# A change to a kernel

A Trainium2 kernel in Tile. Each change is traced through the code before it is run; then its result is given, and at the end why.

## The inputs

From the reference program:

~~~python
kernel_name = 'mk_conv_attn_hybrid_d2_conv_nchw384_2a8d00'
~~~

The reference program's inputs, by name, type and shape:

~~~text
x: float32 [8, 384, 32, 32]
L0_conv_qkv_w: float32 [384, 1152]
L0_conv_qkv_b: float32 [1152]
L0_conv_proj_w: float32 [384, 384]
L0_conv_proj_b: float32 [384]
L0_conv_mlp_w1: float32 [2, 192]
L0_conv_mlp_b1: float32 [192]
L0_conv_mlp_w2: float32 [192, 8]
L0_conv_mlp_b2: float32 [8]
L1_attn_qkv_w: float32 [1152, 384]
L1_attn_proj_w: float32 [384, 384]
L1_attn_proj_b: float32 [384]
L1_ffn_W1: float32 [1536, 384]
L1_ffn_b1: float32 [1536]
L1_ffn_W2: float32 [384, 1536]
L1_ffn_b2: float32 [384]
~~~

## The kernel

This version passes the check below. Parts that the changes do not touch are left out, as marked.

~~~python
from contextlib import ExitStack
import concourse.bass as bass
import concourse.tile as tile
from concourse import bass_isa, mybir
from concourse._compat import with_exitstack
from concourse.bass import ts
from concourse.masks import make_identity
F32 = mybir.dt.float32
AF = mybir.ActivationFunctionType
ALU = mybir.AluOpType
AX = mybir.AxisListType
PSUM = bass.MemoryType.PSUM
DRAM = bass.MemoryType.DRAM
P = 128
B, C, IH, IW = 8, 384, 32, 32
N = IH * IW
KC = C // P
MT = N // P
HALF = 512
NH = N // HALF
H0, D0 = 8, 48
S0 = 64
NP0 = H0 // 2
HID = 192
HC = HID // 2
RW = 2 * IW - 1
NREL = RW * RW
QROWS = P // IW
GW = 2 * IH - QROWS
GROUPS = 32
H1, D1 = 6, 64
NP1 = H1 // 2
FF = 4 * C
FC = FF // P
NG = 5
QB = 128.0
QEPS = 1e-5
QTOP = QB - QEPS
LAG = 2
def _pipeline(units, first, second):
    held = []
    for u in units:
        held.append((u, first(u)))
        if len(held) > LAG:
# ... lines 45 to 55 stand in the diff
        nc.vector.memset(gn_eps, 1e-5)
        gmat = const.tile([P, KC, C], F32, tag="gmat", name="gmat")
        nc.sync.dma_start(gmat, ins["gmat"].rearrange("(k p) c -> p k c", p=P))
        wqk = const.tile([P, KC, 2, H0, S0], F32, tag="wqk", name="wqk")
        wv = const.tile([P, KC, C], F32, tag="wv", name="wv")
        bqk = const.tile([P, 2, NP0], F32, tag="bqk", name="bqk")
        bv = const.tile([P, C], F32, tag="bv", name="bv")
        wp = const.tile([P, NP0, C], F32, tag="wp", name="wp")
        bp = const.tile([P, KC], F32, tag="bp", name="bp")
        nc.gpsimd.memset(wqk, 0.0)
        nc.gpsimd.memset(bqk, 0.0)
        nc.gpsimd.memset(wp, 0.0)
        qkv_w, qkv_b = ins["L0_conv_qkv_w"], ins["L0_conv_qkv_b"]
        for k in range(KC):
            for s in range(2):
                nc.sync.dma_start(
                    wqk[:, k, s, :, 0:D0],
                    qkv_w[ts(k, P), ts(s, C)].rearrange("p (h d) -> p h d", d=D0),
                )
        nc.sync.dma_start(wv, qkv_w[:, 2 * C : 3 * C].rearrange("(k p) c -> p k c", p=P))
        nc.sync.dma_start(bv, qkv_b[2 * C : 3 * C].partition_broadcast(P))
        for h in range(H0):
            rows = slice((h % 2) * S0, (h % 2) * S0 + D0)
            for s in range(2):
                at = s * C + h * D0
                nc.sync.dma_start(bqk[rows, s, h // 2 : h // 2 + 1], qkv_b[at : at + D0].unsqueeze(1))
            nc.sync.dma_start(wp[rows, h // 2, :], ins["L0_conv_proj_w"][ts(h, D0), :])
        with nc.allow_non_contiguous_dma(reason="a bias, once"):
# ... lines 84 to 133 stand in the diff
                nc.vector.tensor_scalar(
                    xn[:, k, :], xt[:, k, :], gmean[:, k : k + 1], rstd[:, k : k + 1],
                    ALU.subtract, ALU.mult,
# ... lines 137 to 143 stand in the diff
                        start=(k == 0), stop=(k == KC - 1),
                    )
                nc.vector.tensor_add(
                    v[:, mt, :, 0:D0],
                    pv[:, 0:C].rearrange("p (h d) -> p h d", d=D0),
# ... lines 149 to 158 stand in the diff
                            wqk[:, k, s, 2 * pair : 2 * pair + 2, :].rearrange("p h d -> p (h d)"),
                            xn[:, k, ts(h, HALF)],
                            start=(k == 0), stop=(k == KC - 1),
                        )
                    bias = bqk[:, s, pair : pair + 1]
                    if s == 0:
                        nc.vector.tensor_scalar(
                            qk[:, s, ts(h, HALF)], pq, bias, D0**-0.5, ALU.add, ALU.mult
                        )
                    else:
# ... lines 169 to 178 stand in the diff
                if pair not in qks:
# ... lines 180 to 186 stand in the diff
                    nc.tensor.matmul(
                        s[:, ts(m, HALF)], qk[rows, 0, ts(t, P)], qk[rows, 1, ts(m, HALF)],
                        start=True, stop=True,
                    )
                e = sp.tile([P, N], F32, tag="e", name="e" + name)
                mx = small.tile([P, 1], F32, tag="mx", name="mx" + name)
                w0 = GW - IH - QROWS * t
                nc.vector.tensor_tensor_reduce(
                    out=e, in0=s, in1=grow[:, h, w0 : w0 + IH, :].rearrange("p w c -> p (w c)"),
                    scale=1.0, scalar=-3.4e38, op0=ALU.add, op1=ALU.max, accum_out=mx,
                )
                nmx = small.tile([P, 1], F32, tag="nmx", name="nmx" + name)
                nc.vector.tensor_scalar_mul(nmx, mx, -1.0)
                den = small.tile([P, 1], F32, tag="den", name="den" + name)
                nc.scalar.activation(e, e, AF.Exp, bias=nmx, accum_out=den)
                rden = small.tile([P, 1], F32, tag="rden", name="rden" + name)
                nc.vector.reciprocal(rden, den)
                nc.gpsimd.tensor_scalar(e, e, rden, 1.0, ALU.mult, ALU.mult)
                return e
            def weigh(u, e):
                pair, q2, j, i = u
# ... lines 208 to 218 stand in the diff
                        nc.scalar.copy(pt[:, 0:4, i, :], tp)
                    else:
                        nc.vector.tensor_copy(pt[:, 4:8, i, :], tp)
# ... lines 222 to 228 stand in the diff
                        start=(m == 0), stop=(m == MT - 1),
                    )
                nc.scalar.copy(oT[rows, pair, ts(q2, 2 * P)], po[rows, 0 : 2 * P])
            units = [
                (pair, q2, j, i)
                for pair in range(NP0) for q2 in range(MT // 2) for j in range(2) for i in range(2)
            ]
# ... lines 236 to 242 stand in the diff
                            start=(k == 0), stop=(k == NP0 - 1),
# ... lines 244 to 256 stand in the diff
        once = ctx.enter_context(tc.tile_pool(name="r_once", bufs=1))
        pool = ctx.enter_context(tc.tile_pool(name="r_pool", bufs=2))
        psum = ctx.enter_context(tc.tile_pool(name="r_psum", bufs=2, space=PSUM))
        dram = ctx.enter_context(tc.tile_pool(name="r_dram", bufs=1, space=DRAM))
        rel = once.tile([2, NREL], F32, tag="rel", name="rel")
        w1 = once.tile([2, HID], F32, tag="w1", name="w1")
        b1 = once.tile([HC, 2], F32, tag="b1", name="b1")
        w2 = once.tile([HC, 2, H0], F32, tag="w2", name="w2")
        b2 = once.tile([H0, 1], F32, tag="b2", name="b2")
        nc.sync.dma_start(rel, ins["rel"])
        nc.sync.dma_start(w1, ins["L0_conv_mlp_w1"])
        with nc.allow_non_contiguous_dma(reason="a bias, once"):
            nc.sync.dma_start(b1, ins["L0_conv_mlp_b1"].rearrange("(k p) -> p k", p=HC))
        nc.sync.dma_start(w2, ins["L0_conv_mlp_w2"].rearrange("(k p) h -> p k h", p=HC))
        nc.sync.dma_start(b2, ins["L0_conv_mlp_b2"].unsqueeze(1))
        table = once.tile([H0, NREL], F32, tag="table", name="table")
        for at in range(0, NREL, HALF):
            n = min(HALF, NREL - at)
            hid = pool.tile([HC, 2, HALF], F32, tag="hid", name=f"hid{at}")
            for k in range(2):
                ph = psum.tile([HC, HALF], F32, tag="ph", name=f"ph{at}_{k}")
                nc.tensor.matmul(
                    ph[:, :n], w1[:, ts(k, HC)], rel[:, at : at + n], start=True, stop=True
                )
                nc.scalar.activation(hid[:, k, :n], ph[:, :n], AF.Gelu, bias=b1[:, k : k + 1])
            pb = psum.tile([H0, HALF], F32, tag="pb", name=f"pb{at}")
            for k in range(2):
                nc.tensor.matmul(
                    pb[:, :n], w2[:, k, :], hid[:, k, :n], start=(k == 0), stop=(k == 1)
                )
            nc.vector.tensor_scalar_add(table[:, at : at + n], pb[:, :n], b2)
        flat = dram.tile([H0, NREL], F32, tag="flat", name="flat")
        nc.sync.dma_start(flat, table)
        run = (GW - 1) * RW + IW
        for h in range(H0):
            wide = pool.tile([P, GW, RW], F32, tag="wide", name=f"wide{h}")
            src = flat[h : h + 1, :]
            for dy in range(QROWS):
                nc.sync.dma_start(
                    wide[ts(dy, IW)].rearrange("p w c -> p (w c)")[:, :run],
                    bass.AP(src.tensor, src.offset + dy * RW, [[1, IW], [1, run]]),
                )
            last = wide[:, GW - 1, IW - 1 : IW]
            nc.vector.tensor_copy(
                grow[:, h], bass.AP(last.tensor, last.offset, [last.ap[0], [-RW, GW], [-1, IW]])
            )
def _layer1(tc, ins, x1, out):
    nc = tc.nc
    with ExitStack() as ctx:
        const = ctx.enter_context(tc.tile_pool(name="b_const", bufs=1))
        def chunked(name, cols):
            t = const.tile([P, ins[name].shape[0] // P, cols], F32, tag=name, name=name)
            nc.sync.dma_start(t, ins[name].rearrange("(k p) c -> p k c", p=P))
            return t
        def per_partition(name):
            n = ins[name].shape[0] // P
            t = const.tile([P, n], F32, tag=name, name=name)
            with nc.allow_non_contiguous_dma(reason="a bias, once"):
                nc.sync.dma_start(t, ins[name].rearrange("(k p) -> p k", p=P))
            return t
        wqkv = chunked("L1_attn_qkv_wT", 3 * C)
        wp = chunked("L1_attn_proj_wT", C)
        w1 = chunked("L1_ffn_W1T", FF)
        w2 = chunked("L1_ffn_W2T", C)
        bp = per_partition("L1_attn_proj_b")
        b1 = per_partition("L1_ffn_b1")
        b2 = per_partition("L1_ffn_b2")
        eps = const.tile([P, 1], F32, tag="eps", name="eps")
        nc.vector.memset(eps, 1e-5)
        ones = const.tile([P, P], F32, tag="ones", name="ones")
        nc.vector.memset(ones, 1.0)
        cmean = const.tile([P, P], F32, tag="cmean", name="cmean")
        nc.vector.memset(cmean, 1.0 / C)
        hmean = const.tile([P, P], F32, tag="hmean", name="hmean")
        hvar = const.tile([P, P], F32, tag="hvar", name="hvar")
        for t, n in ((hmean, D1), (hvar, D1 - 1)):
            nc.vector.memset(t, 0.0)
            for j in range(2):
                nc.vector.memset(t[ts(j, D1), ts(j, D1)], 1.0 / n)
        v = const.tile([P, MT, C], F32, tag="v", name="v")
        ps = ctx.enter_context(tc.tile_pool(name="b_ps", bufs=4, space=PSUM))
        def mm(name):
            return ps.tile([P, HALF], F32, tag="p", name=name)
        def mm2(name):
            return ps.tile([P, NH, HALF], F32, tag="p", name=name)
        with tc.tile_pool(name="b_sign", bufs=1) as sign_pool:
            _sign_weights(nc, sign_pool, mm, ones, w1, FF, "w1")
            _sign_weights(nc, sign_pool, mm, ones, w2, C, "w2")
        xp = ctx.enter_context(tc.tile_pool(name="b_x", bufs=2))
        one = ctx.enter_context(tc.tile_pool(name="b_one", bufs=1))
        work = ctx.enter_context(tc.tile_pool(name="b_work", bufs=18))
        tmp = ctx.enter_context(tc.tile_pool(name="b_tmp", bufs=3))
        small = ctx.enter_context(tc.tile_pool(name="b_small", bufs=2))
        def load(b):
            t = xp.tile([P, KC, N], F32, tag="x", name=f"bx{b}")
            nc.sync.dma_start(t, x1[b].rearrange("(k p) n -> p k n", p=P))
            return t
        def normalise(name, srcs, dsts, mean_w, var_w, bias):
            pm = mm("m" + name)
# ... lines 356 to 359 left out
            pv = mm("v" + name)
# ... lines 361 to 364 left out
            sd = tmp.tile([P, HALF], F32, tag="sd", name="sd" + name, bufs=2)
# ... lines 366 to 376 left out
        def attention(b, xt, tn):
            qk = {}
            for pair in range(NP1):
                for s in range(2):
                    t = work.tile([P, N], F32, tag="w", name=f"qk{b}_{pair}_{s}")
                    qk[pair, s] = t
                    for h in range(NH):
                        pq = mm(f"pq{b}_{pair}_{s}_{h}")
# ... lines 385 to 394 left out
            for mt in range(MT):
                pv = mm(f"pv{b}_{mt}")
# ... lines 397 to 402 left out
            oT = one.tile([P, KC, N], F32, tag="o", name=f"oT{b}")
            acc, total, last = {}, {}, []
            def product(*args, **flags):
                made = nc.tensor.matmul(*args, **flags)
                if last:
                    tc.add_manual_dep(
# ... lines 409 to 412 left out
                        reason="the order of the array's shapes",
                    )
                last.append(made.ins)
            def scores(u):
                pair, mt = u
                s = [mm2(f"s{b}_{pair}_{mt}_{j}") for j in range(2)]
                for h in range(NH):
                    for j in range(2):
                        rows = ts(j, D1)
                        product(
                            s[j][:, h], qk[pair, 1][rows, ts(mt, P)], qk[pair, 0][rows, ts(h, HALF)],
                            start=True, stop=True,
                        )
                es = []
                for j in range(2):
                    e = work.tile([P, N], F32, tag="w", name=f"e{b}_{pair}_{mt}_{j}")
                    nc.scalar.activation(
                        e, s[j].rearrange("p h q -> p (h q)"), AF.Exp, scale=D1**-0.5
                    )
                    es.append(e)
                    if mt == 0:
                        total[pair, j] = e
                    elif mt == 1:
                        t = work.tile([P, N], F32, tag="w", name=f"t{b}_{pair}_{j}")
                        nc.vector.tensor_add(t, total[pair, j], e)
                        total[pair, j] = t
                    else:
                        nc.vector.tensor_add(total[pair, j], total[pair, j], e)
                return es
            def weigh(u, es):
                pair, mt = u
                if mt == 0:
                    acc[pair] = mm2(f"o{b}_{pair}")
                po = acc[pair]
                for h in range(NH):
                    for j in range(2):
                        at = pair * P + j * D1
                        product(
                            po[ts(j, D1), h], v[:, mt, at : at + D1], es[j][:, ts(h, HALF)],
                            start=(mt == 0), stop=(mt == MT - 1),
                        )
                if mt == MT - 1:
                    sums = mm2(f"sum{b}_{pair}")
                    for h in range(NH):
                        for j in range(2):
                            product(
                                sums[ts(j, D1), h], ones[:, 0:D1], total[pair, j][:, ts(h, HALF)],
                                start=True, stop=True,
                            )
                    r = work.tile([P, N], F32, tag="w", name=f"r{b}_{pair}")
                    nc.vector.reciprocal(r, sums.rearrange("p h q -> p (h q)"))
                    nc.vector.tensor_mul(oT[:, pair], po.rearrange("p h q -> p (h q)"), r)
            units = [(pair, mt) for pair in range(NP1) for mt in range(MT)]
            _pipeline(units, scores, weigh)
            for h in range(NH):
                for m in range(KC):
                    pp = mm(f"pp{b}_{h}_{m}")
# ... lines 470 to 474 left out
                    xs = xt[:, m, ts(h, HALF)]
                    nc.vector.scalar_tensor_tensor(xs, pp, bp[:, m : m + 1], xs, ALU.add, ALU.add)
        def quant_scale(name, parts):
            mine = small.tile([P, 1], F32, tag="qm", name="qm" + name)
            nc.vector.tensor_reduce(mine, parts, AX.X, ALU.max)
            top = small.tile([P, 1], F32, tag="qt", name="qt" + name)
            nc.gpsimd.partition_all_reduce(top, mine, P, bass_isa.ReduceOp.max)
            nc.vector.tensor_scalar_add(top, top, QEPS)
            nc.vector.reciprocal(top, top)
            nc.vector.tensor_scalar_mul(top, top, QB)
            return top
        def linear(name, w, bias, srcs, dsts):
            n = len(dsts)
            parts = small.tile([P, n * NH], F32, tag="parts" + str(n), name="parts" + name)
            for m in range(n):
                for h in range(NH):
                    py = mm(f"py{name}_{m}_{h}")
                    for k, s in enumerate(srcs):
                        nc.tensor.matmul(
                            py, w[:, k, ts(m, P)], s[:, ts(h, HALF)],
                            start=(k == 0), stop=(k == len(srcs) - 1),
                        )
                    d = dsts[m][:, ts(h, HALF)]
                    nc.scalar.activation(d, py, AF.Identity, bias=bias[:, m : m + 1])
                    at = m * NH + h
                    nc.vector.tensor_reduce(
                        parts[:, at : at + 1], d, AX.X, ALU.max, apply_absolute_value=True
                    )
            return parts
        def feed_forward(b, xt, tn):
            y1 = [work.tile([P, N], F32, tag="w", name=f"y1_{b}_{m}") for m in range(FC)]
            parts = linear(f"1_{b}", w1, b1, [tn[:, k] for k in range(KC)], y1)
            r = quant_scale(f"1_{b}", parts)
            for y in y1:
                nc.vector.tensor_scalar(y, y, r, QTOP, ALU.mult, ALU.min)
                nc.gpsimd.tensor_scalar_max(y, y, -QTOP)
                nc.scalar.activation(y, y, AF.Gelu)
            y2 = one.tile([P, KC, N], F32, tag="o", name=f"y2_{b}")
            outs = [y2[:, k] for k in range(KC)]
            parts = linear(f"2_{b}", w2, b2, y1, outs)
            r = quant_scale(f"2_{b}", parts)
            for k in range(KC):
                nc.vector.tensor_scalar(outs[k], outs[k], r, QTOP, ALU.mult, ALU.min)
                nc.vector.scalar_tensor_tensor(
                    xt[:, k], outs[k], -QTOP, xt[:, k], ALU.max, ALU.add
                )
        ahead = load(0)
        for b in range(B):
            xt = ahead
            if b + 1 < B:
                ahead = load(b + 1)
            tn = one.tile([P, KC, N], F32, tag="tn", name=f"tn{b}")
            layer_norm(f"a{b}", xt, tn)
            attention(b, xt, tn)
            if b < NG * (B // NG):
                assert B // NG == 1
                tn = one.tile([P, KC, N], F32, tag="tn", name=f"un{b}")
                layer_norm(f"f{b}", xt, tn)
                feed_forward(b, xt, tn)
            nc.sync.dma_start(out[b].rearrange("(k p) h w -> p k (h w)", p=P), xt)
def _sign_weights(nc, pool, mm, ones, w, n_out, name):
    chunks = w.shape[1]
    size = n_out // NG
    sums = pool.tile([P, NG], F32, tag="sums", name="sums" + name)
    for g in range(NG):
        nc.vector.tensor_reduce(sums[:, g : g + 1], w[:, :, ts(g, size)], AX.XY, ALU.add)
    pm = mm("mean" + name)
    nc.tensor.matmul(pm[:, 0:NG], ones, sums, start=True, stop=True)
    mean = pool.tile([P, NG], F32, tag="mean", name="mean" + name)
    nc.vector.tensor_scalar_mul(mean, pm[:, 0:NG], 1.0 / (size * chunks * P))
    s = pool.tile([P, chunks, n_out], F32, tag="s", name="s" + name)
    for g in range(NG):
        z = w[:, :, ts(g, size)]
        nc.vector.tensor_scalar(z, z, mean[:, g : g + 1], None, ALU.subtract)
    nc.vector.memset(w[:, :, NG * size :], 0.0)
    nc.scalar.activation(s, w, AF.Sign)
    nc.vector.tensor_sub(s, s, w)
    nc.vector.tensor_add(w, w, s)
# ... lines 553 to 560 stand in the diff
    "L0_conv_mlp_b1", "L0_conv_mlp_w2", "L0_conv_mlp_b2", "L1_attn_proj_b", "L1_ffn_b1", "L1_ffn_b2",
]
_TRANSPOSED = ["L1_attn_qkv_w", "L1_attn_proj_w", "L1_ffn_W1", "L1_ffn_W2"]
def _constants(np):
    axis = np.arange(-(IH - 1), IH, dtype=np.float32) / np.float32(IH - 1)
    rel = np.stack([np.repeat(axis, RW), np.tile(axis, RW)])
    group = np.arange(C) // (C // GROUPS)
    gmat = np.where(group[:, None] == group[None, :], np.float32(GROUPS / C), np.float32(0))
    return {"rel": rel.astype(np.float32), "gmat": gmat.astype(np.float32)}
def kernel(**inputs):
    import numpy as _np
    import concourse.bacc as _bacc
    import concourse.tile as _tile
    from concourse import mybir as _mybir
    from concourse.bass_utils import run_bass_kernel_spmd as _run
    given = {name: _np.ascontiguousarray(inputs[name]) for name in _AS_IS}
    for name in _TRANSPOSED:
        given[name + "T"] = _np.ascontiguousarray(_np.asarray(inputs[name]).T)
    given.update(_constants(_np))
    nc = _bacc.Bacc("TRN2", target_bir_lowering=False, num_devices=1)
    arrays, args = {}, {}
    for name, a in given.items():
        arrays[f"in_{name}_dram"] = a
        args[name] = nc.dram_tensor(
            f"in_{name}_dram", a.shape, _mybir.dt.from_np(a.dtype), kind="ExternalInput"
        ).ap()
    out = nc.dram_tensor("out_0_dram", (B, C, IH, IW), F32, kind="ExternalOutput").ap()
    with _tile.TileContext(nc) as tc:
        tile_conv_attn_hybrid(tc, args, out)
    r = _run(nc, [arrays], core_ids=[0])
    return r.results[0]["out_0_dram"]
~~~

## The check

Each version is built for the chip and then run in the instruction-level simulator with its race detector on. The run must end, and the outputs must be finite and agree with the reference within bounds. A version can fail by a data race, a semaphore race, a deadlock, NaN or inf, wrong values, a read of memory that it has not written, or a refusal by the build. The simulator fills memory that was never written with NaN and refuses most reads of bytes that still belong to an earlier tile. Tile gives a tile its slot at its first write; tiles of one tag take their slots in the order in which the code first writes them, while other ready work may be reordered; a deadlock over slots is found when the kernel is built.

## Change 1, to the kernel above

~~~diff
--- before.py
+++ after.py
@@ -45,11 +45,299 @@
             second(*held.pop(0))
     for h in held:
         second(*h)
-def _layer0(tc, ins, x1):
+def _layer0(tc, ins, x1, flag):
     nc = tc.nc
     x = ins["x"]
     with ExitStack() as ctx:
         const = ctx.enter_context(tc.tile_pool(name="a_const", bufs=1))
+        xp = ctx.enter_context(tc.tile_pool(name="a_x", bufs=1))
+        qkp = ctx.enter_context(tc.tile_pool(name="a_qk", bufs=NP0))
+        ep = ctx.enter_context(tc.tile_pool(name="a_e", bufs=9))
+        small = ctx.enter_context(tc.tile_pool(name="a_small", bufs=2))
+        dram = ctx.enter_context(tc.tile_pool(name="a_dram", bufs=2, space=DRAM))
+        ps = ctx.enter_context(tc.tile_pool(name="a_ps", bufs=4, space=PSUM))
+        def mm2(name):
+            return ps.tile([P, NH, HALF], F32, tag="p", name=name)
+        def etile(name, shape=(P, N)):
+            return ep.tile(list(shape), F32, tag="e", name=name)
+        def flat2(t):
+            return t.rearrange("p h q -> p (h q)")
+        gn_eps = const.tile([GROUPS, 1], F32, tag="gn_eps", name="gn_eps")
+        nc.vector.memset(gn_eps, 1e-5)
+        w1 = const.tile([2, HID], F32, tag="w1", name="w1")
+        b1 = const.tile([HC, 2], F32, tag="b1", name="b1")
+        w2 = const.tile([HC, 2, H0], F32, tag="w2", name="w2")
+        b2 = const.tile([H0, 1], F32, tag="b2", name="b2")
+        nc.scalar.dma_start(w1, ins["L0_conv_mlp_w1"])
+        with nc.allow_non_contiguous_dma(reason="a bias, once"):
+            nc.scalar.dma_start(b1, ins["L0_conv_mlp_b1"].rearrange("(k p) -> p k", p=HC))
+        nc.scalar.dma_start(w2, ins["L0_conv_mlp_w2"].rearrange("(k p) h -> p k h", p=HC))
+        nc.scalar.dma_start(b2, ins["L0_conv_mlp_b2"].unsqueeze(1))
+        table = dram.tile([H0, NREL], F32, tag="table", name="table", bufs=1)
+        def load(b):
+            t = xp.tile([P, KC, N], F32, tag="xn", name=f"xn{b}")
+            nc.sync.dma_start(t, x[b].rearrange("(k p) h w -> p k (h w)", p=P))
+            return t
+        first = load(0)
+        SP = S0 - D0
+        wqk = const.tile([P, KC, 2, H0, S0], F32, tag="wqk", name="wqk")
+        wv = const.tile([P, KC, C], F32, tag="wv", name="wv")
+        bqk = const.tile([P, 2, NP0], F32, tag="bqk", name="bqk")
+        bv = const.tile([P, C], F32, tag="bv", name="bv")
+        wp = const.tile([P, NP0, C], F32, tag="wp", name="wp")
+        bp = const.tile([P, KC], F32, tag="bp", name="bp")
+        nc.vector.memset(wqk, 0.0)
+        nc.gpsimd.memset(bqk, 0.0)
+        nc.gpsimd.memset(wp, 0.0)
+        qkv_w, qkv_b = ins["L0_conv_qkv_w"], ins["L0_conv_qkv_b"]
+        for k in range(KC):
+            for s in range(2):
+                nc.sync.dma_start(
+                    wqk[:, k, s, :, 0:D0],
+                    qkv_w[ts(k, P), ts(s, C)].rearrange("p (h d) -> p h d", d=D0),
+                )
+        nc.scalar.dma_start(wv, qkv_w[:, 2 * C : 3 * C].rearrange("(k p) c -> p k c", p=P))
+        nc.scalar.dma_start(bv, qkv_b[2 * C : 3 * C].partition_broadcast(P))
+        for h in range(H0):
+            at = (h % 2) * S0
+            for s in range(2):
+                of = s * C + h * D0
+                nc.scalar.dma_start(
+                    bqk[at : at + D0, s, h // 2 : h // 2 + 1], qkv_b[of : of + D0].unsqueeze(1)
+                )
+            nc.scalar.dma_start(
+                wp[at + SP : at + S0, h // 2, :], ins["L0_conv_proj_w"][ts(h, D0), :]
+            )
+        with nc.allow_non_contiguous_dma(reason="a bias, once"):
+            nc.scalar.dma_start(bp, ins["L0_conv_proj_b"].rearrange("(k p) -> p k", p=P))
+        v = const.tile([P, MT, H0, S0], F32, tag="v", name="v")
+        nc.gpsimd.memset(v, 1.0)
+        oT = const.tile([P, NP0, N], F32, tag="oT", name="oT")
+        sums = const.tile([P, B, NP0, 2 * N // P], F32, tag="sums", name="sums")
+        grow = const.tile([P, H0, GW, IW], F32, tag="grow", name="grow")
+        WR = GW // 4
+        def bias_table():
+            for at in range(0, NREL, HALF):
+                n = min(HALF, NREL - at)
+                rel = etile(f"rel{at}", (2, HALF))
+                nc.sync.dma_start(rel[:, :n], ins["rel"][:, at : at + n])
+                hid = etile(f"hid{at}", (HC, 2, HALF))
+                ph = mm2(f"ph{at}")
+                for k in range(2):
+                    nc.tensor.matmul(
+                        ph[0:HC, k, :n], w1[:, ts(k, HC)], rel[:, :n], start=True, stop=True
+                    )
+                for k in range(2):
+                    nc.scalar.activation(
+                        hid[:, k, :n], ph[0:HC, k, :n], AF.Gelu, bias=b1[:, k : k + 1]
+                    )
+                pb = mm2(f"pb{at}")
+                for k in range(2):
+                    nc.tensor.matmul(
+                        pb[0:H0, 0, :n], w2[:, k, :], hid[:, k, :n], start=(k == 0), stop=(k == 1)
+                    )
+                part = etile(f"part{at}", (H0, HALF))
+                nc.vector.tensor_scalar_add(part[:, :n], pb[0:H0, 0, :n], b2)
+                nc.sync.dma_start(table[:, at : at + n], part[:, :n])
+        def grow_part(h, c):
+            run = (WR - 1) * RW + IW
+            wide = etile(f"wide{h}_{c}", (P, WR, RW))
+            for dy in range(QROWS):
+                src = table[h : h + 1, :]
+                at = src.offset + (WR * c + QROWS - 1 - dy) * RW + IW - 1
+                nc.sync.dma_start(
+                    wide[ts(dy, IW)].rearrange("p w c -> p (w c)")[:, :run],
+                    bass.AP(src.tensor, at, [[-1, IW], [1, run]]),
+                )
+            if c % 2 == 0:
+                nc.scalar.copy(grow[:, h, ts(c, WR), :], wide[:, :, 0:IW])
+            else:
+                nc.vector.tensor_copy(grow[:, h, ts(c, WR), :], wide[:, :, 0:IW])
+        def group_norm(b, xn):
+            stats = small.tile([P, KC, NH, 6], F32, tag="gst", name=f"gst{b}")
+            for k in range(KC):
+                for h in range(NH):
+                    nc.vector.bn_stats(stats[:, k, h, :], xn[:, k, ts(h, HALF)])
+            there = dram.tile([C, NH * 6], F32, tag="there", name=f"there{b}")
+            back = dram.tile([C, 2], F32, tag="back", name=f"back{b}")
+            gs = small.tile([GROUPS, C // GROUPS * NH, 6], F32, tag="gs", name=f"gs{b}")
+            mv = small.tile([GROUPS, 2], F32, tag="gmv", name=f"gmv{b}")
+            of = small.tile([GROUPS, C // GROUPS, 2], F32, tag="gof", name=f"gof{b}")
+            sc = small.tile([P, KC, 2], F32, tag="gsc", name=f"gsc{b}")
+            with nc.allow_non_contiguous_dma(reason="statistics"):
+                nc.sync.dma_start(
+                    there.rearrange("(k p) s -> p k s", p=P), stats.rearrange("p k h s -> p k (h s)")
+                )
+                nc.sync.dma_start(
+                    gs.rearrange("g n s -> g (n s)"),
+                    there.rearrange("(g r) s -> g (r s)", g=GROUPS),
+                )
+            nc.vector.bn_aggr(mv, gs)
+            nc.scalar.activation(mv[:, 1:2], mv[:, 1:2], AF.Sqrt, bias=gn_eps)
+            nc.vector.reciprocal(mv[:, 1:2], mv[:, 1:2])
+            nc.vector.tensor_scalar(
+                mv[:, 0:1], mv[:, 0:1], mv[:, 1:2], -1.0, ALU.mult, ALU.mult
+            )
+            nc.vector.tensor_copy(of, mv.unsqueeze(1).to_broadcast([GROUPS, C // GROUPS, 2]))
+            with nc.allow_non_contiguous_dma(reason="statistics"):
+                nc.sync.dma_start(
+                    back.rearrange("(g r) s -> g (r s)", g=GROUPS), of.rearrange("g r s -> g (r s)")
+                )
+                nc.sync.dma_start(sc, back.rearrange("(k p) s -> p k s", p=P))
+            for k in range(KC):
+                nc.gpsimd.tensor_scalar(
+                    xn[:, k, :], xn[:, k, :], sc[:, k, 1:2], sc[:, k, 0:1], ALU.mult, ALU.add
+                )
+        def project_qk(b, xn):
+            qk = {}
+            for pair in range(NP0):
+                t = qkp.tile([P, 2, N], F32, tag="qk", name=f"qk{b}_{pair}")
+                qk[pair] = t
+                for s in range(2):
+                    pq = mm2(f"pq{b}_{pair}_{s}")
+                    for k in range(KC):
+                        for h in range(NH):
+                            nc.tensor.matmul(
+                                pq[:, h],
+                                wqk[:, k, s, 2 * pair : 2 * pair + 2, :].rearrange("p h d -> p (h d)"),
+                                xn[:, k, ts(h, HALF)],
+                                start=(k == 0), stop=(k == KC - 1),
+                            )
+                    bias = bqk[:, s, pair : pair + 1]
+                    if s == 0:
+                        nc.vector.tensor_scalar(
+                            t[:, s], flat2(pq), bias, D0**-0.5, ALU.add, ALU.mult
+                        )
+                    else:
+                        nc.scalar.activation(t[:, s], flat2(pq), AF.Identity, bias=bias)
+            return qk
+        def project_v(b, xn):
+            for m2 in range(MT // 2):
+                pv = mm2(f"pv{b}_{m2}")
+                for i in range(2):
+                    for k in range(KC):
+                        nc.tensor.matmul(
+                            pv[:, i, 0:C], xn[:, k, ts(2 * m2 + i, P)], wv[:, k, :],
+                            start=(k == 0), stop=(k == KC - 1),
+                        )
+                for i in range(2):
+                    nc.vector.tensor_add(
+                        v[:, 2 * m2 + i, :, SP:S0],
+                        pv[:, i, 0:C].rearrange("p (h d) -> p h d", d=D0),
+                        bv.rearrange("p (h d) -> p h d", d=D0),
+                    )
+        acc = {}
+        def scores(b, qk, u):
+            pair, mt = u
+            s = [mm2(f"s{b}_{pair}_{mt}_{j}") for j in range(2)]
+            for h in range(NH):
+                for j in range(2):
+                    rows = slice(j * S0, j * S0 + D0)
+                    nc.tensor.matmul(
+                        s[j][:, h], qk[pair][rows, 1, ts(mt, P)], qk[pair][rows, 0, ts(h, HALF)],
+                        start=True, stop=True,
+                    )
+            w0 = GW - IH - QROWS * mt
+            es = []
+            for j in range(2):
+                e = etile(f"e{b}_{pair}_{mt}_{j}")
+                nc.vector.tensor_add(
+                    e, flat2(s[j]),
+                    grow[:, 2 * pair + j, w0 : w0 + IH, :].rearrange("p w c -> p (w c)"),
+                )
+                nc.scalar.activation(e, e, AF.Exp)
+                es.append(e)
+            return es
+        def weigh(b, u, es):
+            pair, mt = u
+            if mt == 0:
+                acc[b, pair] = mm2(f"o{b}_{pair}")
+            po = acc[b, pair]
+            for h in range(NH):
+                for j in range(2):
+                    nc.tensor.matmul(
+                        po[ts(j, S0), h], v[:, mt, 2 * pair + j, :], es[j][:, ts(h, HALF)],
+                        start=(mt == 0), stop=(mt == MT - 1),
+                    )
+            if mt < MT - 1:
+                return
+            o = oT[:, pair]
+            nc.scalar.copy(o, flat2(po))
+            sd = dram.tile([2, N], F32, tag="sd", name=f"sd{b}_{pair}")
+            rd = dram.tile([2, N], F32, tag="rd", name=f"rd{b}_{pair}")
+            mine = sums[:, b, pair]
+            inv = small.tile([P, 2 * N // P], F32, tag="inv", name=f"inv{b}_{pair}")
+            for j in range(2):
+                nc.sync.dma_start(sd[j : j + 1], oT[j * S0 : j * S0 + 1, pair])
+            with nc.allow_non_contiguous_dma(reason="sums"):
+                nc.sync.dma_start(mine, sd.rearrange("j (p c) -> (j p) c", c=2 * N // P))
+                nc.vector.reciprocal(inv, mine)
+                nc.sync.dma_start(rd.rearrange("j (p c) -> (j p) c", c=2 * N // P), inv)
+            rb = etile(f"rb{b}_{pair}")
+            for j in range(2):
+                nc.sync.dma_start(rb[ts(j, S0)], rd[j].partition_broadcast(S0))
+            nc.gpsimd.tensor_mul(o, o, rb)
+        def project_out(b):
+            for m in range(KC):
+                res = etile(f"res{b}_{m}")
+                nc.sync.dma_start(res, x[b, ts(m, P)].rearrange("p h w -> p (h w)"))
+                pp = mm2(f"pp{b}_{m}")
+                for k in range(NP0):
+                    for h in range(NH):
+                        nc.tensor.matmul(
+                            pp[:, h], wp[:, k, ts(m, P)], oT[:, k, ts(h, HALF)],
+                            start=(k == 0), stop=(k == NP0 - 1),
+                        )
+                nc.vector.scalar_tensor_tensor(
+                    res, flat2(pp), bp[:, m : m + 1], res, ALU.add, ALU.add
+                )
+                nc.sync.dma_start(x1[b][ts(m, P), :], res)
+        units = [(pair, mt) for pair in range(NP0) for mt in range(MT)]
+        with tc.manual_schedule(engines={mybir.EngineType.PE}):
+            group_norm(0, first)
+            bias_table()
+            for h in range(2):
+                for c in range(4):
+                    grow_part(h, c)
+            qk = project_qk(0, first)
+            project_v(0, first)
+            for b in range(B):
+                held = [(u, scores(b, qk, u)) for u in units[:LAG]]
+                if b > 0:
+                    project_out(b - 1)
+                xn = None
+                for i, u in enumerate(units[LAG:]):
+                    held.append((u, scores(b, qk, u)))
+                    if len(held) == LAG + 1:
+                        weigh(b, *held.pop(0))
+                    if b == 0 and i < 24:
+                        grow_part(2 + i // 4, i % 4)
+                    if i == 2 and b + 1 < B:
+                        xn = load(b + 1)
+                        group_norm(b + 1, xn)
+                if b + 1 < B:
+                    qk = project_qk(b + 1, xn)
+                for h in held:
+                    weigh(b, *h)
+                if b + 1 < B:
+                    project_v(b + 1, xn)
+            project_out(B - 1)
+        every = sums.rearrange("p b n c -> p (b n c)")
+        good = const.tile([P, B * NP0 * 2 * N // P], F32, tag="good", name="good")
+        nc.vector.tensor_scalar(good, every, 1e-20, None, ALU.is_ge)
+        nc.vector.tensor_scalar(every, every, 1e30, None, ALU.is_le)
+        nc.vector.tensor_mul(good, good, every)
+        nc.vector.tensor_scalar(good, good, -1.0, 1.0, ALU.mult, ALU.add)
+        bad = const.tile([P, 1], F32, tag="bad", name="bad")
+        worst = const.tile([P, 1], F32, tag="worst", name="worst")
+        nc.vector.tensor_reduce(bad, good, AX.X, ALU.max)
+        nc.gpsimd.partition_all_reduce(worst, bad, P, bass_isa.ReduceOp.max)
+        nc.vector.tensor_copy(flag, worst)
+def _layer0_shifted(tc, ins, x1):
+    nc = tc.nc
+    x = ins["x"]
+    with ExitStack() as ctx:
+        const = ctx.enter_context(tc.tile_pool(name="g_const", bufs=1))
         ident = const.tile([P, P], F32, tag="ident", name="ident")
         make_identity(nc, ident)
         gn_eps = const.tile([P, 1], F32, tag="gn_eps", name="gn_eps")
@@ -84,50 +372,50 @@
             nc.sync.dma_start(bp, ins["L0_conv_proj_b"].rearrange("(k p) -> p k", p=P))
         grow = const.tile([P, H0, GW, IW], F32, tag="grow", name="grow")
         _relative_bias(tc, ins, grow)
-        xp = ctx.enter_context(tc.tile_pool(name="a_x", bufs=2))
-        one = ctx.enter_context(tc.tile_pool(name="a_one", bufs=1))
-        two = ctx.enter_context(tc.tile_pool(name="a_two", bufs=2))
-        sp = ctx.enter_context(tc.tile_pool(name="a_s", bufs=4))
-        small = ctx.enter_context(tc.tile_pool(name="a_small", bufs=4))
-        ps_s = ctx.enter_context(tc.tile_pool(name="a_ps_s", bufs=2, space=PSUM))
-        ps_t = ctx.enter_context(tc.tile_pool(name="a_ps_t", bufs=2, space=PSUM))
-        ps_m = ctx.enter_context(tc.tile_pool(name="a_ps_m", bufs=2, space=PSUM))
+        xp = ctx.enter_context(tc.tile_pool(name="g_x", bufs=1))
+        one = ctx.enter_context(tc.tile_pool(name="g_one", bufs=1))
+        two = ctx.enter_context(tc.tile_pool(name="g_two", bufs=2))
+        sp = ctx.enter_context(tc.tile_pool(name="g_s", bufs=4))
+        small = ctx.enter_context(tc.tile_pool(name="g_small", bufs=4))
+        ps_s = ctx.enter_context(tc.tile_pool(name="g_ps_s", bufs=2, space=PSUM))
+        ps_t = ctx.enter_context(tc.tile_pool(name="g_ps_t", bufs=2, space=PSUM))
+        ps_m = ctx.enter_context(tc.tile_pool(name="g_ps_m", bufs=2, space=PSUM))
         v = one.tile([P, MT, H0, S0], F32, tag="v", name="v")
         nc.gpsimd.memset(v, 0.0)
         def mm(name):
             return ps_m.tile([P, HALF], F32, tag="mm", name=name)
         def load(b):
-            t = xp.tile([P, KC, N], F32, tag="x", name=f"x{b}")
-            nc.sync.dma_start(t, x[b].rearrange("(k p) h w -> p k (h w)", p=P))
+            t = xp.tile([P, KC, N], F32, tag="x", name="x")
+            nc.sync.dma_start(t, x[bass.ds(b, 1)].rearrange("o (k p) h w -> p (o k) (h w)", p=P))
             return t
         def group_norm(b, xt, xn):
-            stats = small.tile([P, KC, NH, 6], F32, tag="gst", name=f"gst{b}")
-            mv = small.tile([P, KC, 2], F32, tag="gmv", name=f"gmv{b}")
+            stats = small.tile([P, KC, NH, 6], F32, tag="gst", name=f"gst")
+            mv = small.tile([P, KC, 2], F32, tag="gmv", name=f"gmv")
             for k in range(KC):
                 for h in range(NH):
                     nc.vector.bn_stats(stats[:, k, h, :], xt[:, k, ts(h, HALF)])
                 nc.vector.bn_aggr(mv[:, k, :], stats[:, k])
-            pm = mm(f"gm{b}")
+            pm = mm(f"gm")
             for m in range(KC):
                 for k in range(KC):
                     nc.tensor.matmul(
                         pm[:, m : m + 1], gmat[:, k, ts(m, P)], mv[:, k, 0:1],
                         start=(k == 0), stop=(k == KC - 1),
                     )
-            gmean = small.tile([P, KC], F32, tag="gmean", name=f"gmean{b}")
+            gmean = small.tile([P, KC], F32, tag="gmean", name=f"gmean")
             nc.vector.tensor_copy(gmean, pm[:, 0:KC])
-            d = small.tile([P, KC], F32, tag="gd", name=f"gd{b}")
+            d = small.tile([P, KC], F32, tag="gd", name=f"gd")
             nc.vector.tensor_sub(d, mv[:, :, 0], gmean)
             nc.vector.tensor_mul(d, d, d)
             nc.vector.tensor_add(d, d, mv[:, :, 1])
-            pv = mm(f"gv{b}")
+            pv = mm(f"gv")
             for m in range(KC):
                 for k in range(KC):
                     nc.tensor.matmul(
                         pv[:, m : m + 1], gmat[:, k, ts(m, P)], d[:, k : k + 1],
                         start=(k == 0), stop=(k == KC - 1),
                     )
-            rstd = small.tile([P, KC], F32, tag="grstd", name=f"grstd{b}")
+            rstd = small.tile([P, KC], F32, tag="grstd", name=f"grstd")
             nc.scalar.activation(rstd, pv[:, 0:KC], AF.Sqrt, bias=gn_eps)
             nc.vector.reciprocal(rstd, rstd)
             for k in range(KC):
@@ -137,7 +425,7 @@
                 )
         def project_v(b, xn):
             for mt in range(MT):
-                pv = mm(f"pv{b}_{mt}")
+                pv = mm(f"pv{mt}")
                 for k in range(KC):
                     nc.tensor.matmul(
                         pv[:, 0:C], xn[:, k, ts(mt, P)], wv[:, k, :],
@@ -149,10 +437,10 @@
                     bv.rearrange("p (h d) -> p h d", d=D0),
                 )
         def project_qk(b, pair, xn):
-            qk = two.tile([P, 2, N], F32, tag="qk", name=f"qk{b}_{pair}")
+            qk = two.tile([P, 2, N], F32, tag="qk", name=f"qk{pair}")
             for s in range(2):
                 for h in range(NH):
-                    pq = mm(f"pq{b}_{pair}_{s}_{h}")
+                    pq = mm(f"pq{pair}_{s}_{h}")
                     for k in range(KC):
                         nc.tensor.matmul(
                             pq,
@@ -169,10 +457,10 @@
                         nc.scalar.activation(qk[:, s, ts(h, HALF)], pq, AF.Identity, bias=bias)
             return qk
         def batch(b, xt):
-            xn = one.tile([P, KC, N], F32, tag="xn", name=f"xn{b}")
+            xn = one.tile([P, KC, N], F32, tag="xn", name=f"xn")
             group_norm(b, xt, xn)
             project_v(b, xn)
-            oT = one.tile([P, NP0, N], F32, tag="oT", name=f"oT{b}")
+            oT = one.tile([P, NP0, N], F32, tag="oT", name=f"oT")
             qks, pts = {}, {}
             def scores(u):
                 pair, q2, j, i = u
@@ -180,7 +468,7 @@
                     qks[pair] = project_qk(b, pair, xn)
                 qk = qks[pair]
                 t, h = 2 * q2 + i, 2 * pair + j
-                name = f"{b}_{h}_{t}"
+                name = f"{h}_{t}"
                 rows = slice(j * S0, j * S0 + D0)
                 s = ps_s.tile([P, N], F32, tag="s", name="s" + name)
                 for m in range(NH):
@@ -208,11 +496,11 @@
                 h = 2 * pair + j
                 if i == 0:
                     pts[pair, q2, j] = two.tile(
-                        [P, MT, 2, P], F32, tag="pt", name=f"pt{b}_{h}_{q2}"
+                        [P, MT, 2, P], F32, tag="pt", name=f"pt{h}_{q2}"
                     )
                 pt = pts[pair, q2, j]
                 for g in range(2):
-                    tp = ps_t.tile([P, 4, P], F32, tag="t", name=f"t{b}_{h}_{q2}_{i}_{g}")
+                    tp = ps_t.tile([P, 4, P], F32, tag="t", name=f"t{h}_{q2}_{i}_{g}")
                     for m in range(4):
                         nc.tensor.transpose(tp[:, m, :], e[:, ts(4 * g + m, P)], ident)
                     if g == 0:
@@ -222,7 +510,7 @@
                 if i == 0:
                     return
                 rows = slice(j * S0, (j + 1) * S0)
-                po = mm(f"po{b}_{h}_{q2}")
+                po = mm(f"po{h}_{q2}")
                 for m in range(MT):
                     nc.tensor.matmul(
                         po[rows, 0 : 2 * P], v[:, m, h, :], pt[:, m].rearrange("p i q -> p (i q)"),
@@ -236,7 +524,7 @@
             _pipeline(units, scores, weigh)
             for h in range(NH):
                 for m in range(KC):
-                    pp = mm(f"pp{b}_{h}_{m}")
+                    pp = mm(f"pp{h}_{m}")
                     for k in range(NP0):
                         nc.tensor.matmul(
                             pp, wp[:, k, ts(m, P)], oT[:, k, ts(h, HALF)],
@@ -244,13 +532,9 @@
                         )
                     xs = xt[:, m, ts(h, HALF)]
                     nc.vector.scalar_tensor_tensor(xs, pp, bp[:, m : m + 1], xs, ALU.add, ALU.add)
-            nc.sync.dma_start(x1[b].rearrange("(k p) n -> p k n", p=P), xt)
-        ahead = load(0)
-        for b in range(B):
-            xt = ahead
-            if b + 1 < B:
-                ahead = load(b + 1)
-            batch(b, xt)
+            nc.sync.dma_start(x1[bass.ds(b, 1)].rearrange("o (k p) n -> p (o k) n", p=P), xt)
+        with tc.For_i(0, B, 1) as b:
+            batch(b, load(b))
 def _relative_bias(tc, ins, grow):
     nc = tc.nc
     with ExitStack() as ctx:
@@ -553,8 +837,13 @@
 @with_exitstack
 def tile_conv_attn_hybrid(ctx: ExitStack, tc: tile.TileContext, ins, out):
     dram = ctx.enter_context(tc.tile_pool(name="x1", bufs=1, space=DRAM))
-    x1 = [dram.tile([C, N], F32, tag=f"x1_{b}", name=f"x1_{b}") for b in range(B)]
-    _layer0(tc, ins, x1)
+    x1 = dram.tile([B, C, N], F32, tag="x1", name="x1")
+    state = ctx.enter_context(tc.tile_pool(name="state", bufs=1))
+    flag = state.tile([P, 1], mybir.dt.int32, tag="flag", name="flag")
+    _layer0(tc, ins, x1, flag)
+    out_of_range = tc.nc.values_load(flag[0:1, 0:1])
+    with tc.If(out_of_range > 0):
+        _layer0_shifted(tc, ins, x1)
     _layer1(tc, ins, x1, out)
 _AS_IS = [
     "x", "L0_conv_qkv_w", "L0_conv_qkv_b", "L0_conv_proj_w", "L0_conv_proj_b", "L0_conv_mlp_w1",
~~~

### Trace

1. The hunks, in the order of the diff.
- `_layer0` is rewritten. It has new pools `a_const`, `a_x` (1), `a_qk` (4), `a_e` (9), `a_small` (2), `a_dram` (2) and `a_ps` (4). Scores now have keys on the partitions. `grow` is filled in pieces by `grow_part`, the softmax sums come from ones in `v`, and range flags come from `sums`.
- The old body becomes `_layer0_shifted`. Its pools are renamed `g_*`, x has one buffer, and names lose `{b}`.
- Its load and store use `bass.ds(b, 1)`, and the batch loop is `tc.For_i`.
- `x1` becomes one DRAM tile `[B, C, N]`. A `state` pool holds the int32 `flag`, which gates the shifted layer through `values_load` and `tc.If`.

2. SBUF space of the new `_layer0`, bytes per partition.
- Large constants: wqk 12288, wv 4608, bv 1536, wp 6144, v 16384, oT 16384, sums 2048, grow 8*60*32*4 = 61440, w1 768, good 2048. Together 123648.
- Eight small constants, rounded to 32 bytes, add 288, giving 123936.
- a_x 12288, a_qk 4*8192 = 32768, a_e 9*4096 = 36864 (`wide` is 15*63*4 = 3780 and `hid` is 4096).
- a_small is about 2*960 = 1920, and flag is 32.
- The total is 207808. The Trainium skill's SBUF page gives about 208 KiB usable, so about 5,000 bytes remain. It fits.
- The shifted layer's main part is 91136 + 12288 + 45056 + 32768 + 16384 = 197632 plus small tiles, which also fits.

3. PSUM. `mm2` is `[P, 2, 512]` fp32, two banks, and 4 slots make 8 banks. Each matmul output such as `pq[:, h]` or `pv[:, i, 0:C]` stays in one bank. In `weigh`, `po[ts(j, S0), h]` puts j=0 in quadrants 0-1 and j=1 in quadrants 2-3. Could the second `start=True` clear the first group's bits? The PSUM page bounds the clear to the bank and the written quadrants, so the groups are separate. That closes it.

4. Padding in `v` and `oT`. `nc.gpsimd.memset(v, 1.0)` fills everything, and `project_v` rewrites columns 16:64. Output rows 0-15 of each half are therefore sums and rows 16-63 are data. `wp` is zeroed and then loaded at `at + SP : at + S0`, rows 16-63 and 80-127. The sum rows meet zero weights, so this agrees.

5. The sums round trip. `sd` is `[2, 1024]`. With c=16, `(j p) c` is 128 by 16, which matches `mine`. `rd` has the same form, and `rb[ts(j, S0)]` writes both halves before `tensor_mul(o, o, rb)`. Tile orders the DRAM tile accesses. No gap is found.

6. Group norm. `gs` is `[32, 24, 6]`, 12 channels times 2 halves per group. `mv[:, 1:2]` becomes rstd and `mv[:, 0:1]` becomes -mean*rstd. The apply is x*rstd + offset, and the algebra is right.

7. Table addresses in `grow_part`. At c=3, dy=0 the start is (45+3)*63+31 = 3055. The run is 14*63+32 = 914, so the last element is 3968, which equals NREL-1. At c=0, dy=3, partition 31 the start is 0. In bounds. The value at (w, dy) is table row w+3-dy, and with w = 28-4mt+qy this is 31+qy-(4mt+dy), the query row minus the key row. It is correct for the transposed layout. The copy reads only `0:IW` of each row, and the last row is loaded to exactly 32 columns.

8. Slots. At batch 0, scores for units 0 and 1 take 4 e tiles and unit 2 takes 6. `weigh` frees 2 and one `wide` is added. Nine slots cover this, with `rb` and `res` beside it. In PSUM, one `po` plus two score tiles leaves a slot. `load(b + 1)` at i=2 reuses the one xn slot, whose last readers, `project_v(b, xn)`, precede it. The four qk tiles of b+1 come after all scores of b. No cycle is found.

9. Are the pieces of `grow` written before they are read? Before batch 0, `for h in range(2): for c in range(4): grow_part(h, c)` fills heads 0 and 1. In the loop the order is `held.append((u, scores(b, qk, u)))`, then `weigh`, then `grow_part(2 + i // 4, i % 4)`. By hand:
- i=0 scores unit 2 (pair 0, mt 2) and reads heads 0 and 1, which are complete. It then writes head 2, c=0.
- i=1, 2, 3 write head 2, c=1, 2, 3.
- i=4, 5 write head 3, c=0, 1.
- i=6 scores `units[LAG + 6]` = unit 8. MT is 8, so that is pair 1, mt 0.

Unit 8 reads `grow[:, 2 * pair + j, w0 : w0 + IH, :]` for heads 2 and 3 with w0 = 60-32-0 = 28, rows 28 to 59. With WR=15, piece 1 is rows 15-29, piece 2 rows 30-44 and piece 3 rows 45-59. Head 2 is complete. Head 3 has only rows 0-29. Piece 2 is traced later in this same trip and piece 3 at i=7.

10. Could another line fill head 3 rows 30-59 earlier? `grow` has no memset and only `grow_part` writes it. Could the scheduler move the later write ahead? The write comes after the read in the code, so Tile records it as write-after-read and keeps it behind. `manual_schedule` names only PE. The suspicion stands: `nc.vector.tensor_add(e, flat2(s[j]), grow[...])` for unit 8, j=1 reads unwritten bytes.

11. Later trips. Unit 9 at i=7 has w0=24 and reads rows 24-55 of head 3 before piece 3 is written. Unit 16 comes at i=14, where head 5 has only c=0 and 1 (i=12, 13), so the fault repeats. Unit 24 comes at i=22, where head 7 has only c=0 and 1. The lead of LAG=2 units is exactly what the fill schedule does not allow for.

12. Consequence and the remaining hunks. The simulator holds NaN in those bytes. If the read were let through, they would pass through `Exp` into `po` and `sums`. `is_ge` on NaN would presumably give 0, so the flag becomes 1 and the shifted layer could overwrite `x1` with finite values. The final output might then be right, but the unwritten read has already happened. In the shifted layer, `x[bass.ds(b, 1)]` with `p (o k)` keeps the shape `[P, 3, 1024]`, and the one-buffer x is loaded, updated and stored per trip. `flag` is written by `tensor_copy(flag, worst)` before `values_load`.

13. Weighing. Space, banks, slots and formulas close. The read of head 3 rows 30-59 by unit 8 before its pieces 2 and 3 exist is certain on every schedule, and it is met in batch 0. Forecast: a read of never-written memory. It might be labelled as NaN on the way, since the fill value is NaN, but the unwritten read is the first event.

Verdict before the run: it reads memory that it has not written, or goes out of bounds (chance of passing: 6 in 100).

### Result

The version was refused by the build.

~~~text
ValueError: I-282: neuron-cc cannot compile the DMA traced at kernel.py:148. Its source access pattern on table_92 is [[-1, 32], [1, 914]] ([step, count] in elements, after Bass reshaped it to match the other side), starting at element 220. Dim 0 has a step of -1, and only a later dim may step backwards through DRAM. Issue one DMA for each step of dim 0, or copy in forward order and reorder afterwards (a matmul with a flipped identity reverses the partitions of finite values).
  line 879, in kernel: r = _run(nc, [arrays], core_ids=[0])
~~~

## Trying a fix

The build refuses the load in `grow_part`: `[[-1, IW], [1, run]]` is the message's `[[-1, 32], [1, 914]]`, and for h=0, c=0, dy=0 its start is 3 * 63 + 31 = 220. Dim 0 carries the partitions and steps backwards, because keys now lie there and the index falls with the key. All 128 calls share this form. A repair must supply the table in reverse: `rel` is antisymmetric, so negating it reverses the table. The load can then run forward from row `GW - WR * (c + 1) + dy`, and the copy can turn the free dims, as `_relative_bias` does; one DMA per partition would need 32 times as many. Step 9's fault remains behind this refusal, so the fill must also lead by `LAG` pieces.

~~~diff
--- before.py
+++ after.py
@@ -122,4 +122,5 @@
                 rel = etile(f"rel{at}", (2, HALF))
                 nc.sync.dma_start(rel[:, :n], ins["rel"][:, at : at + n])
+                nc.vector.tensor_scalar_mul(rel[:, :n], rel[:, :n], -1.0)
                 hid = etile(f"hid{at}", (HC, 2, HALF))
                 ph = mm2(f"ph{at}")
@@ -145,13 +146,15 @@
             for dy in range(QROWS):
                 src = table[h : h + 1, :]
-                at = src.offset + (WR * c + QROWS - 1 - dy) * RW + IW - 1
+                at = src.offset + (GW - WR * (c + 1) + dy) * RW
                 nc.sync.dma_start(
                     wide[ts(dy, IW)].rearrange("p w c -> p (w c)")[:, :run],
-                    bass.AP(src.tensor, at, [[-1, IW], [1, run]]),
-                )
+                    bass.AP(src.tensor, at, [[1, IW], [1, run]]),
+                )
+            last = wide[:, WR - 1, IW - 1 : IW]
+            turned = bass.AP(last.tensor, last.offset, [last.ap[0], [-RW, WR], [-1, IW]])
             if c % 2 == 0:
-                nc.scalar.copy(grow[:, h, ts(c, WR), :], wide[:, :, 0:IW])
+                nc.scalar.copy(grow[:, h, ts(c, WR), :], turned)
             else:
-                nc.vector.tensor_copy(grow[:, h, ts(c, WR), :], wide[:, :, 0:IW])
+                nc.vector.tensor_copy(grow[:, h, ts(c, WR), :], turned)
         def group_norm(b, xn):
             stats = small.tile([P, KC, NH, 6], F32, tag="gst", name=f"gst{b}")
@@ -300,4 +303,6 @@
                 for c in range(4):
                     grow_part(h, c)
+            for n in range(LAG):
+                grow_part(2 + n // 4, n % 4)
             qk = project_qk(0, first)
             project_v(0, first)
@@ -311,6 +316,6 @@
                     if len(held) == LAG + 1:
                         weigh(b, *held.pop(0))
-                    if b == 0 and i < 24:
-                        grow_part(2 + i // 4, i % 4)
+                    if b == 0 and i + LAG < 24:
+                        grow_part(2 + (i + LAG) // 4, (i + LAG) % 4)
                     if i == 2 and b + 1 < B:
                         xn = load(b + 1)
~~~

Every table load now steps forward, and its last element is (45 + 3) * 63 + 31 + 913 = 3968, the end of a row. The turned copy reads rows 14 to 0 and columns 31 to 0, all loaded. Eight pieces of heads 2 and 3 precede unit 8, sixteen precede unit 16 and 24 precede unit 24. No tile is added. The risks are a backward read on ScalarE and a further fault in the shifted layer that the refusal hid. Chance of passing: 77 in 100.

The patched version passed the check.

The run confirms that the build accepts the forward loads and that the outputs agree; the patched version was not run on a chip. The patch cures the refusal. No run tested the earlier fill alone. The forecast's "its last element" is 3968 only at c=0, dy=3. The sentence "A repair must supply the table in reverse" is too strict: the message also allows a forward copy whose partitions a matmul with a flipped identity reverses afterwards. Reversing each `part` and storing it from column `NREL - at - n` would also supply the reversed table.

## Why change 1 failed

The rule comes from the message: dim 0 of a DRAM source may not step backwards, and only a later dim may. Before the change, `_relative_bias` kept to it: queries lay on the partitions, so its load ran forward and the engine copy turned the free dims.

The second fault rests on another rule: the bytes of a tile that a `tensor_add` reads must be written before it reads them, and here Tile keeps the later write of the same bytes behind the earlier read.

On a chip. The build refuses this version, so no program exists and nothing reaches a chip.

The trace in hindsight. Step 7 missed the fault. Its bounds and its mapping hold, but it never asked whether a DMA may step backwards over the partitions. The printed code gave a hint: `_relative_bias` reads DRAM with `[[1, IW], [1, run]]` and reverses afterwards in an engine copy, with negative steps in free dims only.

Steps 9 to 11 name a second fault, and the code supports it. No run shows it, because the build stopped first, and the patched version mends both faults at once. Step 13 went wrong in its forecast: it made the unwritten read the first event, met in batch 0, but the build refused the version before any read could happen.

To carry over. When a change gives a DMA a DRAM source pattern, check the sign of its dim 0 step, as it stands once reshaped to match the other side, as well as its bounds and values: this build refuses a backward step there.
